# Attention pipeline rescheduled: row maxima run half a step later, and the bank-7 transposes and combined-head work move to new slots

A Trainium2 kernel in raw Bass, reviewed for correctness before it was run.

## The reference

~~~python
import numpy as np
import jax
import jax.numpy as jnp
def _softmax(x, axis=-1):
    return jax.nn.softmax(x, axis=axis)
def _gelu(x):
    return jax.nn.gelu(x, approximate=True)
def _silu(x):
    return jax.nn.silu(x)
def _sigmoid(x):
    return jax.nn.sigmoid(x)
def _layernorm(x, axis=-1, eps=1e-05):
    m = jnp.mean(x, axis=axis, keepdims=True)
    v = jnp.var(x, axis=axis, keepdims=True)
    return (x - m) / jnp.sqrt(v + eps)
def _scatter_add(tgt, idx, src, axis=0):
    return tgt.at[idx].add(src)
def _segment_sum(src, seg, n):
    return jax.ops.segment_sum(src, seg, n)
kernel_name = 'mk_macaron_d1_jaxref_r8_591c04'
def setup_inputs(seed: int=0):
    np.random.seed(seed)
    _w = jnp.asarray
    def _L0_attn_setup():
        import math
        import jax, jax.numpy as jnp
        import numpy as np
        PI = math.pi
        PHI = (1 + math.sqrt(5)) / 2
        B, T, D, H = (4, 128, 128, 16)
        DH = D // H
        def _chamber_beta_init(n_heads, layer_depth=0.5):
            lo = layer_depth * 0.5
            hi = 0.5 + layer_depth * 0.5
            frac = np.arange(n_heads) / max(n_heads - 1, 1)
            depth = lo + frac * (hi - lo)
            return (0.5 + 0.2 * (1.0 - 2.0 * depth)).astype(np.float32)
        key = jax.random.key(seed)
        ks = jax.random.split(key, 10)
        s = 0.02
        x = jax.random.normal(ks[0], (B, T, D), dtype=jnp.float32)
        Wa = jax.random.normal(ks[1], (D, H), jnp.float32) * s
        ba = jnp.zeros((H,), jnp.float32)
        We = jax.random.normal(ks[2], (D, H), jnp.float32) * s
        be = jnp.zeros((H,), jnp.float32)
        Wi = jax.random.normal(ks[3], (D, D), jnp.float32) * s
        Wo = jax.random.normal(ks[4], (D, D), jnp.float32) * s
        Wv = jax.random.normal(ks[5], (D, D), jnp.float32) * s
        Wout = jax.random.normal(ks[6], (D, D), jnp.float32) * s
        chi = jnp.ones((H,), jnp.float32)
        beta_p = jnp.asarray(_chamber_beta_init(H))
        iv_p = jnp.full((H,), 0.5, jnp.float32)
        ov_p = jnp.full((H,), 0.5, jnp.float32)
        return {'x': x, 'Wa': Wa, 'ba': ba, 'We': We, 'be': be, 'Wi': Wi, 'Wo': Wo, 'Wv': Wv, 'Wout': Wout, 'chi': chi, 'beta_p': beta_p, 'iv_p': iv_p, 'ov_p': ov_p}
    _L0_attn_in = _L0_attn_setup()
    def _L0_ffn_setup():
        import jax, jax.numpy as jnp
        import numpy as np
        B, S, D = (4, 512, 128)
        E, I = (8, 256)
        CAPACITY = 2
        K = max(1, int(S / E * CAPACITY))
        key = jax.random.key(seed)
        k1, k2, k3, k4, k5 = jax.random.split(key, 5)
        x = jax.random.normal(k1, (B, S, D), dtype=jnp.float32)
        gate_w = jax.random.normal(k2, (D, E), dtype=jnp.float32) * 0.006
        Wg = jax.random.normal(k3, (E, D, I), dtype=jnp.float32) * 0.02
        Wu = jax.random.normal(k4, (E, D, I), dtype=jnp.float32) * 0.02
        Wd = jax.random.normal(k5, (E, I, D), dtype=jnp.float32) * 0.02
        return {'x': x, 'gate_w': gate_w, 'Wg': Wg, 'Wu': Wu, 'Wd': Wd}
    _L0_ffn_in = _L0_ffn_setup()
    _d = {'L0_attn_x': _L0_attn_in['x'], 'L0_attn_Wa': _L0_attn_in['Wa'], 'L0_attn_ba': _L0_attn_in['ba'], 'L0_attn_We': _L0_attn_in['We'], 'L0_attn_be': _L0_attn_in['be'], 'L0_attn_Wi': _L0_attn_in['Wi'], 'L0_attn_Wo': _L0_attn_in['Wo'], 'L0_attn_Wv': _L0_attn_in['Wv'], 'L0_attn_Wout': _L0_attn_in['Wout'], 'L0_attn_chi': _L0_attn_in['chi'], 'L0_attn_beta_p': _L0_attn_in['beta_p'], 'L0_attn_iv_p': _L0_attn_in['iv_p'], 'L0_attn_ov_p': _L0_attn_in['ov_p'], 'L0_ffn_gate_w': _L0_ffn_in['gate_w'], 'L0_ffn_Wg': _L0_ffn_in['Wg'], 'L0_ffn_Wu': _L0_ffn_in['Wu'], 'L0_ffn_Wd': _L0_ffn_in['Wd']}
    _x0 = _d['L0_attn_x']
    _d['L0_attn_x'] = jax.random.normal(jax.random.fold_in(jax.random.key(seed), 1), (4, 512, 128), dtype=_x0.dtype)
    del _x0
    return _d
def reference(L0_attn_x, L0_attn_Wa, L0_attn_ba, L0_attn_We, L0_attn_be, L0_attn_Wi, L0_attn_Wo, L0_attn_Wv, L0_attn_Wout, L0_attn_chi, L0_attn_beta_p, L0_attn_iv_p, L0_attn_ov_p, L0_ffn_gate_w, L0_ffn_Wg, L0_ffn_Wu, L0_ffn_Wd):
    def _L0_attn_ref(x, Wa, ba, We, be, Wi, Wo, Wv, Wout, chi, beta_p, iv_p, ov_p):
        import math
        import jax, jax.numpy as jnp
        import numpy as np
        PI = math.pi
        PHI = (1 + math.sqrt(5)) / 2
        B, T, D, H = (4, 128, 128, 16)
        DH = D // H
        def _chamber_beta_init(n_heads, layer_depth=0.5):
            lo = layer_depth * 0.5
            hi = 0.5 + layer_depth * 0.5
            frac = np.arange(n_heads) / max(n_heads - 1, 1)
            depth = lo + frac * (hi - lo)
            return (0.5 + 0.2 * (1.0 - 2.0 * depth)).astype(np.float32)
        Bb, Tt, Dd = x.shape
        Hh = Wa.shape[1]
        dh = Dd // Hh
        scale = math.sqrt(dh)
        aperture = jax.nn.sigmoid(x @ Wa + ba)
        expression = jax.nn.sigmoid(x @ We + be)
        inner = (x @ Wi).reshape(Bb, Tt, Hh, dh).transpose(0, 2, 1, 3)
        outer = (x @ Wo).reshape(Bb, Tt, Hh, dh).transpose(0, 2, 1, 3)
        alignment = jnp.einsum('bhqd,bhkd->bhqk', inner, outer) / scale
        attn_align = jax.nn.softmax(alignment, axis=-1)
        attn = attn_align * aperture.transpose(0, 2, 1)[..., :, None] * expression.transpose(0, 2, 1)[..., None, :]
        attn = attn / (attn.sum(axis=-1, keepdims=True) + 1e-08)
        v = (x @ Wv).reshape(Bb, Tt, Hh, dh).transpose(0, 2, 1, 3)
        converged = jnp.einsum('bhqk,bhkd->bhqd', attn, v)
        beta = jax.nn.sigmoid(beta_p)[None, :, None, None]
        iv = jax.nn.sigmoid(iv_p)[None, :, None, None]
        ov = jax.nn.sigmoid(ov_p)[None, :, None, None]
        angle = PI * beta
        ca, sa = (jnp.cos(angle), jnp.sin(angle))
        x_in = converged * iv
        half = dh // 2
        xr, xi = (x_in[..., :half], x_in[..., half:])
        chambered = jnp.concatenate([xr * ca - xi * sa, xr * sa + xi * ca], axis=-1) * ov
        rotated = chambered * jnp.tanh(chi)[None, :, None, None]
        combined = rotated.transpose(0, 2, 1, 3).reshape(Bb, Tt, Dd)
        return combined @ Wout
    def _L0_ffn_ref(x, gate_w, Wg, Wu, Wd):
        import jax, jax.numpy as jnp
        import numpy as np
        B, S, D = (4, 512, 128)
        E, I = (8, 256)
        CAPACITY = 2
        K = max(1, int(S / E * CAPACITY))
        logits = jnp.einsum('bsd,de->bse', x, gate_w)
        affinity = jax.nn.softmax(logits, axis=-1)
        affinity_T = jnp.transpose(affinity, (0, 2, 1))
        gating, index = jax.lax.top_k(affinity_T, K)
        b_idx = jnp.arange(x.shape[0])[:, None, None]
        x_sel = x[b_idx, index]
        g = jnp.einsum('bekd,edi->beki', x_sel, Wg)
        u = jnp.einsum('bekd,edi->beki', x_sel, Wu)
        h = jax.nn.silu(g) * u
        out = jnp.einsum('beki,eid->bekd', h, Wd)
        contrib = out * gating[..., None]
        x_out = jnp.zeros_like(x).at[b_idx, index].add(contrib)
        return x_out
    x = L0_attn_x
    x = x + 0.5 * _L0_ffn_ref(_layernorm(x, axis=-1), L0_ffn_gate_w, L0_ffn_Wg, L0_ffn_Wu, L0_ffn_Wd)
    x = x + _L0_attn_ref(_layernorm(x, axis=-1), L0_attn_Wa, L0_attn_ba, L0_attn_We, L0_attn_be, L0_attn_Wi, L0_attn_Wo, L0_attn_Wv, L0_attn_Wout, L0_attn_chi, L0_attn_beta_p, L0_attn_iv_p, L0_attn_ov_p)
    x = x + 0.5 * _L0_ffn_ref(_layernorm(x, axis=-1), L0_ffn_gate_w, L0_ffn_Wg, L0_ffn_Wu, L0_ffn_Wd)
    return x
_drawn_inputs = setup_inputs
def setup_inputs(seed=0):
    import zlib
    import numpy as np
    out = dict(_drawn_inputs(seed))
    spreads = {'L0_attn_ba': (0.0, 2.0),
     'L0_attn_be': (0.0, 0.8),
     'L0_attn_chi': (1.0, 0.6),
     'L0_attn_iv_p': (0.5, 0.6),
     'L0_attn_ov_p': (0.5, 0.6)}
    factors = {'L0_attn_Wa': 64.0,
     'L0_attn_We': 8.0,
     'L0_attn_Wi': 8.0,
     'L0_attn_Wo': 8.0,
     'L0_attn_Wv': 8.0,
     'L0_attn_Wout': 8.0,
     'L0_attn_beta_p': 8.0,
     'L0_ffn_gate_w': 8.0,
     'L0_ffn_Wg': 8.0,
     'L0_ffn_Wu': 8.0,
     'L0_ffn_Wd': 8.0}
    for name, (base, spread) in spreads.items():
        noise = np.random.default_rng([zlib.crc32(name.encode()), seed]).standard_normal(out[name].shape)
        drawn = base * np.exp(spread * noise) if base else spread * noise
        out[name] = jnp.asarray(drawn.astype(out[name].dtype))
    for name, factor in factors.items():
        out[name] = (out[name] * factor).astype(out[name].dtype)
    return out
~~~

## The kernel before

This version passed the check below.

Parts that the change does not touch are left out, as marked.

~~~python
import math
from contextlib import ExitStack
import concourse.bass as bass
from concourse import mybir
P = 128
F32 = mybir.dt.float32
F32R = mybir.dt.float32r
F16 = mybir.dt.float16
BF16 = mybir.dt.bfloat16
U32 = mybir.dt.uint32
I32 = mybir.dt.int32
ALU = mybir.AluOpType
ACT = mybir.ActivationFunctionType
AX = mybir.AxisListType
LOWEST = -3.0e38
LN_EPS = 1e-5
SUM_EPS = 1e-8
class Steps:
    def __init__(self, eng, sem, turn=0, per=0):
        self.eng, self.sem, self.before, self.n, self.per = eng, sem, turn * per, 0, per
    def did(self, ins):
        self.n += 1
# ... lines 23 to 27 left out
def macaron_block(nc, x_in, Wa, ba, We, be, Wi, Wo, Wv, Wout, chi, beta_p, iv_p, ov_p, gate_w, Wg, Wu, Wd, out):
    B, S, D = x_in.shape
    H = Wa.shape[1]
    DH = D // H
    E, _, I = Wg.shape
    K = max(1, int(S / E * 2))
    C = S // P
    CL = C // 2
    T = B * C
    BE = B * E
    MI = I // P
    G = 4
    HG = H // G
    PARTS = 4
    ROWS = PARTS * DH
    TILE = P // 2
    MAX_ROW = TILE - 1
    PAIRS = HG // 2
    VW = 32
    SCORE_SCALE = 1.0 / math.sqrt(DH)
    assert D == P and K == P and S == 512 and DH == 8 and H == 16 and MI == 2 and E == 8 and BE == 32
    with ExitStack() as ctx:
        def sb(name, shape, dt=F32):
            return ctx.enter_context(nc.sbuf_tensor(name, shape, dt))
        def sem(name):
            return ctx.enter_context(nc.semaphore(name))
# ... lines 54 to 139 left out
        parts_dram = nc.dram_tensor("parts_dram", [2, B, H, DH, PARTS, S], F32, kind="Internal").ap()
        k_rows_dram = nc.dram_tensor("k_rows_dram", [TILE - ROWS, G * PAIRS * S], F32, kind="Internal").ap()
        ps = ctx.enter_context(nc.psum_tensor("ps", [P, 8, 512], F32))
# ... lines 143 to 152 left out
        def by(n, name):
            return [sem(f"{name}{i}") for i in range(n)]
        dve_norm, var_ready, std_ready = by(3, "dve_norm"), by(3, "var_ready"), by(3, "std_ready")
        xn_ready, xn_turned, xnT_ready = by(3, "xn_ready"), by(3, "xn_turned"), by(3, "xnT_ready")
# ... lines 157 to 175 left out
        scattered, moeT_ready = by(2, "scattered"), by(2, "moeT_ready")
        moe_turned, x_added = by(2, "moe_turned"), by(2, "x_added")
        qk_projected, qk_hi_ready, qk_lo_ready = sem("qk_projected"), sem("qk_hi_ready"), sem("qk_lo_ready")
        hi_stored, lo_stored = ([by(2, f"{name}_stored{u}_") for u in range(2)] for name in ("hi", "lo"))
        vae_projected, vae_ready = sem("vae_projected"), sem("vae_ready")
        gate_exp_ready, gate_one_ready, gates_ready = sem("gate_exp_ready"), sem("gate_one_ready"), sem("gates_ready")
        swap_ready, wout_swapped, dve_rot, act_rot, rot_ready = (
            sem("swap_ready"), sem("wout_swapped"), sem("dve_rot"), sem("act_rot"), sem("rot_ready"))
        stacks_loaded, max_rows_loaded = by(G, "stacks_loaded"), by(G, "max_rows_loaded")
        max_scores_ready = sem("max_scores_ready")
        max_taken = sem("max_taken")
        max_turned, max_rows_ready = sem("max_turned"), sem("max_rows_ready")
        scores_ready = sem("scores_ready")
        probs_ready = sem("probs_ready")
        probs_used = sem("probs_used")
        values_ready = sem("values_ready")
        heads_copied = sem("heads_copied")
        heads_turned = sem("heads_turned")
        dve_heads = sem("dve_heads")
        heads_normed = sem("heads_normed")
        combined_turned, combinedT_ready = sem("combined_turned"), sem("combinedT_ready")
        attention_out, x_attended = sem("attention_out"), sem("x_attended")
        RING = 3
        head_starts = [(hidden_ready[l], MI) for l in range(2)] + [(weighted_ready[l], 1) for l in range(2)] + [
            (scatter_done[l], 2) for l in range(2)] + [
            (max_taken, RING), (scores_ready, 1), (probs_ready, RING), (probs_used, C), (heads_copied, 1),
            (heads_turned, 2), (heads_normed, 1)]
        MAX_UNITS = HG * C
        EXP_UNITS = C * HG
        STACK_DMAS = 2 * 2 * 16
        def ring_bank(step, u):
            return (MAX_UNITS * step + u) % RING
        def max_unit(u):
            return u // HG, (u + 1) % HG
        def ring_wait(n, step, u, first_step):
            return n * MAX_UNITS + (u + 1 + (RING - 1 if step == first_step and u == 0 else 0))
        TURN_BANK, OUT_BANK = (0, 0, 0, 4), (1, 1, 1, 5)
        HEADS_AT, TURN_AT = 3, 4
        NORM_AT = 9
        def after(i, o, per, more=0):
            return i * (2 * per) + (per * o + more)
        def pick_bank(n):
            return 2 + 2 * (n % 3)
        block = ctx.enter_context(nc.Block())
        @block.sync
        def _(sp):
            for b in range(B):
                sp.dma_start(x[:, b * C:(b + 1) * C, :], x_in[b].rearrange("(c p) d -> p c d", p=P)).then_inc(x_loaded[b], 16)
            sp.dma_start(gate_sb[:], gate_w).then_inc(gate_loaded, 16)
            def load_expert(l, e, u):
                sp.dma_start(w_gu[:, u:u + 1, 0, :], Wg.rearrange("e d i -> d e i")[:, bass.ds(e, 1), :]).then_inc(expert_loaded[l][u], 16)
                sp.dma_start(w_gu[:, u:u + 1, 1, :], Wu.rearrange("e d i -> d e i")[:, bass.ds(e, 1), :]).then_inc(expert_loaded[l][u], 16)
                sp.dma_start(wd_sb[:, u:u + 1], Wd.rearrange("e (m p) d -> p e m d", p=P)[:, bass.ds(e, 1)]).then_inc(expert_loaded[l][u], 16)
            load_expert(0, 0, 0)
            load_expert(0, 1, 1)
            for dst, src in ((wi_sb[:], Wi), (wo_sb[:], Wo), (wvae_sb[:, 0:D], Wv), (wvae_sb[:, D:D + H], Wa),
                             (wvae_sb[:, D + H:], We), (wout_sb[:], Wout),
                             (bias_row[:, D:D + H], ba.rearrange("(a h) -> a h", a=1).broadcast_to([P, H])),
                             (bias_row[:, D + H:], be.rearrange("(a h) -> a h", a=1).broadcast_to([P, H]))):
                sp.dma_start(dst, src).then_inc(attn_weights_loaded, 16)
            for n, param in enumerate((beta_p, iv_p, ov_p, chi)):
                each_row = param.rearrange("(h r a) -> h r a", r=1, a=1).broadcast_to([H, DH, 1])
                sp.dma_start(head_params[:, n:n + 1], each_row).then_inc(attn_weights_loaded, 16)
            sp.wait_ge(consts_made, 7)
            quarter_rows = k_rows_dram.rearrange("r (q n t) -> (r q) n t", q=4, t=S // 2)
            sp.dma_start(quarter_rows, zeros[:].bitcast(F32).unsqueeze(1).broadcast_to([P, 4, S // 2])).then_inc(k_rows_stored, 16)
            sp.wait_ge(k_rows_stored, 16)
            sp.wait_ge(ones_row_made, 1)
            sp.dma_start(k_rows_dram[TILE - ROWS - 1:TILE - ROWS].rearrange("r (a t) -> r a t", t=64),
                         ones_row[:].unsqueeze(1).broadcast_to([1, G * PAIRS * S // 64, 64])).then_inc(k_rows_stored, 16)
            def load_experts(l):
                with sp.Fori(1, E // 2) as i:
                    for u in range(2):
# ... lines 249 to 251 left out
            def store_parts(b):
                for half, (parts, ready, stored) in enumerate(((part_hi, qk_hi_ready, hi_stored), (part_lo, qk_lo_ready, lo_stored))):
                    for qk in range(2):
                        blocks = parts_dram[qk, b].rearrange("h d (m n) t -> m n (h d) t", m=2)
                        sp.wait_ge(ready, 2 * b + qk + 1)
                        twice = blocks[half] if qk == 0 else blocks[:, half]
                        sp.dma_start(twice.rearrange("n r t -> r n t"),
                                     parts[:, b % 2, qk, :].bitcast(F32).unsqueeze(1).broadcast_to([P, 2, S])).then_inc(stored[b % 2][qk], 16)
            def load_stacks(b, g):
                for qk, stack in enumerate((q_stack, k_stack)):
                    rows = parts_dram[qk].rearrange("b (g pp jj) d a t -> g jj b (d a) pp t", g=G, pp=PAIRS)
                    for jj in range(2):
                        sp.dma_start(stack[TILE * jj:TILE * jj + ROWS, g].bitcast(F32),
                                     rows[g, jj, bass.ds(b, 1)].squeeze(0)).then_inc(stacks_loaded[g], 16)
            def load_max_rows(n, g):
                sp.wait_ge(max_rows_ready, n + 1)
# ... lines 268 to 309 left out
        def _(pool):
# ... lines 311 to 344 left out
            def affinity_parts(l):
# ... lines 346 to 349 left out
                sources = (aff, rest[:, 0], rest[:, 1])
                done = 0
                for n in range(3):
                    for cl in range(CL):
                        last = nc.gpsimd.tensor_copy(parts[:, cl, :, :, 2 + n], sources[n][:, cl])
                        last.then_inc(pool_facts[l] if n < 2 else facts_ready[l], 1)
                    if n < 2:
                        done += CL
                        pool.wait_ge(pool_facts[l], done)
                        for cl in range(CL):
                            nc.gpsimd.tensor_tensor(rest[:, n, cl], sources[n][:, cl], parts[:, cl, :, :, 2 + n], ALU.subtract).then_inc(pool_facts[l], 1)
                        done += CL
                        pool.wait_ge(pool_facts[l], done)
            def split_weights(l):
                def split(i, o):
# ... lines 365 to 379 left out
            def extend_values(b):
                for g in range(G):
                    if not isinstance(b, int):
                        pool.wait_ge(probs_used, b * (C * G) + (C * (g - G) + 2 * C))
                    heads = slice(g * HG, (g + 1) * HG)
# ... lines 385 to 395 left out
        def _(act):
# ... lines 397 to 415 left out
            def route(l):
# ... lines 417 to 422 left out
                for n in range(2 * B):
                    b, first = n // 2, 4 * (n % 2)
                    act.wait_ge(gathered[l], n + 1)
                    for k, picked in enumerate((picked_hi, picked_lo)):
                        nc.scalar.copy(picked[:, first:first + 4, b, :],
                                       ps[:, pick_bank(n) + k, :].rearrange("p (e s) -> p e s", e=4)).then_inc(picked_ready[l], 1)
            def experts(l):
# ... lines 430 to 481 left out
            def copy_heads(n, slot):
                act.wait_ge(probs_used, n * C + 2 * C)
                act.wait_ge(heads_turned, n + 1)
                nc.scalar.copy(heads_out[:, slot, :], ps[:, 6, :]).then_inc(heads_copied, 1)
            def attend(b, step, has_before, has_next):
                n, g = b * G + step, step % G
                for u in range(EXP_UNITS):
                    act.wait_ge(scores_ready, n * EXP_UNITS + (u + 2))
                    if u % HG == 0:
                        act.wait_ge(probs_used, n * C + (u // HG + 1))
                    nc.scalar.activation(probs[:, u // HG, u % HG, :], ps[:, RING + ring_bank(step, u), :],
                                         ACT.Exp, scale=SCORE_SCALE).then_inc(probs_ready, 1)
                    if u == 2 and has_next:
                        copy_max_rows(n + 1, (g + 1) % 2)
                    if u == HEADS_AT and has_before:
                        copy_heads(n - 1, (g - 1) % 2)
            attend(0, 0, False, True)
            with act.Fori(0, B - 1) as b:
                for step in range(1, G + 1):
                    attend(b, step, True, True)
            for step in range(1, G):
                attend(B - 1, step, True, step < G - 1)
            for b in range(B - 1):
                root(2, b)
# ... lines 506 to 514 left out
        def _(dve):
# ... lines 516 to 530 left out
            def rotation_angles(steps):
# ... lines 532 to 535 left out
                for s in range(2):
                    nc.vector.tensor_copy(swapped[:, :, s], straight[:, :, 1 - s]).then_inc(swap_ready, 1)
                steps.did(nc.vector.tensor_scalar(row_i[:, 1:2], row_i[:, 0:1], 4, None, ALU.bitwise_and))
                dve.wait_ge(act_rot, 2)
                steps.did(nc.vector.tensor_scalar(hp[:, 0:3], hp[:, 0:3], 1.0, None, ALU.add))
                steps.settle()
                steps.did(nc.vector.tensor_scalar(hp[:, 15:16], row_i[:, 1:2], -0.5, 1.0, ALU.mult, ALU.add))
# ... lines 543 to 548 left out
                steps.settle()
                nc.vector.tensor_scalar(hp[:, 9:10], hp[:, 7:8], math.pi / 2, None, ALU.add).then_inc(rot_ready, 1)
            def rotation_rows(steps):
                steps.did(nc.vector.tensor_tensor(hp[:, 12:13], hp[:, 5:6], hp[:, 6:7], ALU.mult))
# ... lines 553 to 559 left out
                steps.did(nc.vector.tensor_tensor(hp[:, 14:15], hp[:, 14:15], hp[:, 15:16], ALU.mult))
                steps.did(nc.vector.tensor_scalar(w_rot[:], wout_sb[:], hp[:, 13:14], None, ALU.mult))
                steps.settle()
                dve.wait_ge(wout_swapped, 1)
# ... lines 564 to 632 left out
            def experts(l):
                def make_place(i, o):
                    u = o % 2
                    dve.wait_ge(scatter_done[l], after(i, o, 1, 1))
                    for b in range(B):
                        nc.vector.tensor_scalar(place[:, u, b, :], token_row[:], indexT[:, b, bass.ds(2 * i + o, 1)], None,
                                                ALU.is_equal).then_inc(place_ready[l], 1)
                def gate_times_up(i, o):
# ... lines 641 to 660 left out
                gate_times_up(0, 1)
                weigh(0, 0, before=False)
                make_place(0, 1)
                with dve.Fori(0, E // 2 - 1) as i:
# ... lines 665 to 669 left out
            def add_moe(l, b):
                dve.wait_ge(moe_turned[l], b + 1)
                xs = x[:, b * C:(b + 1) * C, :].rearrange("p c d -> p (c d)")
                nc.vector.tensor_tensor(xs, xs, ps[:, 4 + b, :], ALU.add).then_inc(x_added[l], 1)
            def take_max(n, step, u):
                g = step % G
                qt, j = max_unit(u)
                dve.wait_ge(max_scores_ready, n * MAX_UNITS + (u + 1))
                col = 2 * (j % 2) + j // 2
                nc.vector.tensor_reduce(neg_max[:, g, col, qt:qt + 1], ps[:, ring_bank(step, u), :], AX.X, ALU.max, negate=True).then_inc(max_taken, 1)
            def take_maxima(n, units):
                for u in units:
                    take_max(n, n, u)
            steps = Steps(dve, dve_norm[0])
            for b in range(B):
# ... lines 685 to 691 left out
            def split_qk_lo(b):
                for qk in range(2):
                    dve.wait_ge(qk_hi_ready, 2 * b + qk + 1)
                    if b >= 2:
                        dve.wait_ge(lo_stored[b % 2][qk], 16 * (b // 2))
                    nc.vector.tensor_tensor(part_lo[:, b % 2, qk, :], ps[:, 4 + qk, :], part_hi[:, b % 2, qk, :].bitcast(F32),
                                            ALU.subtract).then_inc(qk_lo_ready, 1)
            def add_bias(b):
                for w in range(2):
                    n = 2 * b + w
                    dve.wait_ge(vae_projected, n + 1)
                    nc.vector.tensor_tensor(vae[:, 2 * n:2 * n + 2, :], ps[:, 6 + w, 0:2 * (D + 2 * H)].rearrange("p (t f) -> p t f", t=2),
                                            bias_row[:].unsqueeze(1).broadcast_to([P, 2, D + 2 * H]), ALU.add).then_inc(vae_ready, 1)
            steps = Steps(dve, dve_norm[1])
            add_moe(0, 0)
            for b in range(B):
                dve.wait_ge(x_added[0], b + 1)
                norm_stats(1, b, steps)
                if b < B - 1:
                    add_moe(0, b + 1)
                    norm_apply(1, b, steps)
                if b == B - 2:
                    split_qk_lo(0)
            norm_apply(1, B - 1, steps)
            dve.wait_ge(attention_consts, 1)
            add_bias(0)
            split_qk_lo(1)
            add_bias(1)
            split_qk_lo(2)
            add_bias(2)
            take_maxima(0, range(MAX_UNITS))
            split_qk_lo(3)
            take_maxima(1, range(MAX_UNITS // 2))
            add_bias(3)
            take_maxima(1, range(MAX_UNITS // 2, MAX_UNITS))
            dve.wait_ge(gate_exp_ready, 1)
            nc.vector.tensor_scalar(gate_one, gate_exp, 1.0, None, ALU.add).then_inc(gate_one_ready, 1)
            dve.wait_ge(gate_one_ready, 1)
            nc.vector.reciprocal(expression[:], gate_one[:, :, H:]).then_inc(gates_ready, 1)
            nc.vector.tensor_scalar(z_weight[:], gate_one[:, :, 0:H], SUM_EPS, None, ALU.mult).then_inc(gates_ready, 1)
            dve.wait_ge(gates_ready, 2)
            def norm_heads(b, g, steps, between=lambda: None):
                n = b * G + g
                dve.wait_ge(heads_turned, n + 3)
                o = ps[:, 7, :].rearrange("p (c j w) -> p c j w", c=C, j=HG)
                zw = z_weight[:, bass.ds(b * C, C), g * HG:(g + 1) * HG]
                steps.did(nc.vector.tensor_tensor(den_a[:], o[:, :, :, DH + 1], zw, ALU.mult))
                between()
                steps.settle()
                steps.did(nc.vector.tensor_tensor(den_b[:], o[:, :, :, DH], den_a[:], ALU.add))
                between()
                steps.settle()
                steps.did(nc.vector.reciprocal(den_r[:], den_b[:]))
                between()
                steps.settle()
                dst = combined[:, bass.ds(b * C, C), g * HG * DH:(g + 1) * HG * DH].rearrange("p c (j d) -> p c j d", j=HG)
                nc.vector.tensor_tensor(dst, o[:, :, :, 0:DH], den_r[:].unsqueeze(3).broadcast_to([P, C, HG, DH]),
                                        ALU.mult).then_inc(heads_normed, 1)
            def attend(b, step, steps, has_max):
                n = b * G + step
                units = iter(range(MAX_UNITS) if has_max else ())
                def take(count):
                    for _ in range(count):
                        u = next(units, None)
                        if u is not None:
                            take_max(n + 2, step + 2, u)
                take(NORM_AT)
                if step > 0:
                    norm_heads(b, step - 1, steps, lambda: take(1))
                take(MAX_UNITS)
            attend(0, 0, None, True)
            with dve.Fori(0, B - 1) as b:
                steps = Steps(dve, dve_heads, b, 3 * G)
                for step in range(1, G + 1):
                    attend(b, step, steps, True)
                steps.end_turn()
            def copy_combined(b):
                dve.wait_ge(combined_turned, b + 1)
                nc.vector.tensor_copy(combinedT[:, b, :], ps[:, TURN_BANK[b], :]).then_inc(combinedT_ready, 1)
            def add_attention(b):
                dve.wait_ge(attention_out, b + 1)
                xs = x[:, b * C:(b + 1) * C, :].rearrange("p c d -> p (c d)")
                nc.vector.tensor_tensor(xs, xs, ps[:, OUT_BANK[b], :], ALU.add).then_inc(x_attended, 1)
                dve.wait_ge(x_attended, b + 1)
                norm_stats(2, b, norm_steps)
            steps = Steps(dve, dve_heads, B - 1, 3 * G)
            norm_steps = Steps(dve, dve_norm[2])
            attend(B - 1, 1, steps, True)
            copy_combined(0)
            add_attention(0)
            copy_combined(1)
            norm_heads(B - 1, 1, steps)
            add_attention(1)
            copy_combined(2)
            add_attention(2)
            norm_heads(B - 1, 2, steps)
            norm_apply(2, 0, norm_steps)
            norm_heads(B - 1, 3, steps)
            copy_combined(3)
            norm_apply(2, 1, norm_steps)
            add_attention(3)
            norm_apply(2, 2, norm_steps)
            norm_apply(2, 3, norm_steps)
            route(1)
            experts(1)
            for b in range(B):
                add_moe(1, b)
        @block.tensor
        def _(pe):
            def chunk(c):
                return slice(c * P, (c + 1) * P)
            def turn_xn(n, b):
                for c in range(C):
                    pe.wait_ge(xn_ready[n], C * b + c + 1)
                    last = nc.tensor.transpose(ps[:, b, chunk(c)], xn[:, C * b + c, :], ident[:])
                last.then_inc(xn_turned[n], 1)
            def logits(l, b):
                pe.wait_ge(xnT_ready[2 * l], b + 1)
                for c in range(C):
                    col = ((c % CL * 2 + c // CL) * B + b) * E
                    last = nc.tensor.matmul(ps[:, 4, col:col + E], xnT[:, b, chunk(c)], gate_sb[:], start=True, stop=True)
                last.then_inc(logits_ready[l], 1)
            def route(l):
                pe.wait_ge(affinity_ready[l], 1)
                for cl in range(CL):
                    last = nc.tensor.transpose(ps[0:2 * BE, 5, chunk(cl)], affinity[:, cl].rearrange("p h b e -> p (h b e)"), ident[:])
                last.then_inc(affinity_turned[l], 1)
                if l == 0:
                    pe.wait_ge(swap_ready, 2)
                    pe.wait_ge(attn_weights_loaded, 16 * 12)
# ... lines 822 to 827 left out
                nc.tensor.matmul(before[:, :, 0:1], earlier[:], marks[:, :, 0:1], start=True, stop=True, skip_group_check=True)
                nc.tensor.matmul(before[:, :, 1:C + 1], ones[:], marks[:], start=True, stop=False, skip_group_check=True)
                nc.tensor.matmul(before[:, :, 1:C], earlier[:], marks[:, :, 1:C], start=False, stop=False, skip_group_check=True)
                for lag in range(2, C + 1):
                    last = nc.tensor.matmul(before[:, :, lag:C + 1], ones[:], marks[:, :, 0:C + 1 - lag], start=False, stop=lag == C, skip_group_check=True)
                last.then_inc(marks_counted[l], 1)
                if l == 0:
# ... lines 835 to 854 left out
            def experts(l):
                pe.wait_ge(picked_ready[l], 4 * B)
                def gate_up(i, o):
# ... lines 858 to 860 left out
                    def product(bank, k, cols):
                        nc.tensor.matmul(ps[:, bank, :], w_hi[:, u, k, cols], tokens_hi, start=True, stop=False)
                        nc.tensor.matmul(ps[:, bank, :], w_hi[:, u, k, cols], tokens_lo, start=False, stop=False)
                        nc.tensor.matmul(ps[:, bank, :], w_lo[:, u, k, cols], tokens_hi, start=False, stop=True).then_inc(gate_up_done[l], 1)
                    for m in range(MI):
                        cols = slice(m * P, (m + 1) * P)
                        if m == 1 and o > 0:
                            pe.wait_ge(down_copied[l], after(i, o, 1))
                        product(4 + 2 * m, 0, cols)
# ... lines 870 to 884 left out
                def scatter(i, o, final):
# ... lines 886 to 888 left out
                    for b in range(B):
                        nc.tensor.matmul(ps[:, b, :], wy_hi[:, u, b, :], place[:, u, b, :], start=False, stop=False, skip_group_check=True)
                        last = nc.tensor.matmul(ps[:, b, :], wy_lo[:, u, b, :], place[:, u, b, :], start=False, stop=final, skip_group_check=True)
                        if final:
                            last.then_inc(scattered[l], 1)
                    if not final:
                        last.then_inc(scatter_done[l], 1)
                gate_up(0, 0)
# ... lines 897 to 902 left out
                with pe.Fori(0, E // 2 - 1) as i:
                    for o in (1, 2):
                        down(i, o)
                        gate_up(i, o + 1)
                        turn_down(i, o)
                        scatter(i, o - 1, False)
                down(0, E - 1)
                turn_down(0, E - 1)
                scatter(0, E - 2, False)
                scatter(0, E - 1, True)
                pe.wait_ge(weighted_ready[l], E + 1)
# ... lines 914 to 928 left out
                pe.wait_ge(xnT_ready[1], b + 1)
                if b == 0:
                    pe.wait_ge(x_added[0], 2)
                for qk, w in enumerate((wi_sb, wo_sb)):
                    if b > 0:
                        pe.wait_ge(qk_lo_ready, 2 * (b - 1) + qk + 1)
                    nc.tensor.matmul(ps[:, 4 + qk, :], w[:], xnT[:, b, :], start=True, stop=True).then_inc(qk_projected, 1)
            def project_vae(b):
                pe.wait_ge(xnT_ready[1], b + 1)
                if b == 0:
                    pe.wait_ge(x_added[0], B)
                for w in range(2):
                    if b > 0:
                        pe.wait_ge(vae_ready, 2 * (b - 1) + w + 1)
                    if b == 3 and w == 1:
                        pe.wait_ge(max_rows_ready, 1)
                    for c in range(2):
                        f = slice(c * (D + 2 * H), (c + 1) * (D + 2 * H))
                        last = nc.tensor.matmul(ps[:, 6 + w, f], xnT[:, b, chunk(2 * w + c)], wvae_sb[:], start=True, stop=True)
                    last.then_inc(vae_projected, 1)
            turn_xn(1, 0)
            project_qk(0)
            turn_xn(1, 1)
            turn_xn(1, 2)
            project_vae(0)
            project_qk(1)
            project_vae(1)
            turn_xn(1, 3)
            project_qk(2)
            project_vae(2)
            def max_scores(n, step, u):
                g = step % G
                qt, j = max_unit(u)
                rows, pp = slice(TILE * (j % 2), TILE * (j % 2) + MAX_ROW), j // 2
                pe.wait_ge(max_taken, ring_wait(n, step, u, 3))
                nc.tensor.matmul(ps[:, ring_bank(step, u), :], q_stack[rows, g, pp, chunk(qt)], k_stack[rows, g, pp, :],
                                 start=True, stop=True).then_inc(max_scores_ready, 1)
            def turn_max(n, g, normed):
                pe.wait_ge(max_taken, n * MAX_UNITS + (MAX_UNITS + RING))
                if normed is not None:
                    pe.wait_ge(heads_normed, normed)
                of_heads = neg_max[:, g].rearrange("p h c -> p (h c)")
                nc.tensor.transpose(ps[0:HG * C, 7, 0:P], of_heads, ident[:]).then_inc(max_turned, 1)
            def scores(n, step, u):
                g, c, j = step % G, u // HG, u % HG
                pe.wait_ge(probs_ready, ring_wait(n, step, u, 1))
                rows, pp = slice(TILE * (j % 2), TILE * (j % 2) + TILE), j // 2
                nc.tensor.matmul(ps[:, RING + ring_bank(step, u), :], k_stack[rows, g, pp, chunk(c)], q_stack[rows, g, pp, :],
                                 start=True, stop=True).then_inc(scores_ready, 1)
            def products(n, g, c):
                pe.wait_ge(probs_ready, n * EXP_UNITS + (HG * c + HG + RING))
                if c == 0:
                    pe.wait_ge(values_ready, 2 * n + 2)
                    pe.wait_ge(heads_copied, n + 1)
                for j in range(HG):
                    last = nc.tensor.matmul(ps[32 * j:32 * j + 32, 6, :], v_ext[:, g, c, j, :], probs[:, c, j, :],
                                            start=(c == 0), stop=(c == C - 1))
                last.then_inc(probs_used, 1)
            def turn_heads(n, g, rows):
                pe.wait_ge(heads_copied, n + 2)
                pe.wait_ge(max_rows_ready, rows)
                pe.wait_ge(heads_normed, n + 1)
                for qt in range(C):
                    last = nc.tensor.transpose(ps[:, 7, chunk(qt)], heads_out[:, g % 2, chunk(qt)], ident[:])
                last.then_inc(heads_turned, 1)
            def attend(b, step, first=False, last_batch=False):
                g, n = step % G, b * G + step
                pe.wait_ge(max_rows_loaded[g], (b + step // G) * 32 + 32)
                has_max = not last_batch or step < 2
                if has_max:
                    pe.wait_ge(stacks_loaded[(g + 2) % G], (b + (step + 2) // G) * STACK_DMAS + STACK_DMAS)
                has_next = not last_batch or step < G - 1
                for k in range(MAX_UNITS // 2):
                    scores(n, step, 2 * k)
                    if has_max:
                        max_scores(n + 2, step + 2, 2 * k)
                    scores(n, step, 2 * k + 1)
                    if has_max:
                        max_scores(n + 2, step + 2, 2 * k + 1)
                    if k == 0 and has_next:
                        turn_max(n + 1, (g + 1) % G, None if first else n)
                    if last_batch and step > 1:
                        done = 2 * (step - 2) + k // 4
                        if k % 4 == 0 and done < B - 1:
                            turn_combined(done)
                        if k % 4 == 2 and done < B - 1:
                            project_out(done)
                    if k == 1 and not first:
                        products(n - 1, (g - 1) % G, C - 1)
                    if k in (3, 5, 7):
                        products(n, g, k // 2 - 1)
                    if not first and k == TURN_AT:
                        turn_heads(n - 1, g - 1, n + (2 if has_next else 1))
            def first_maxima(n, units):
                pe.wait_ge(stacks_loaded[n], STACK_DMAS)
                for u in units:
                    max_scores(n, n, u)
            pe.wait_ge(xnT_ready[1], B)
            pe.wait_ge(k_rows_filled, 32)
            first_maxima(0, range(RING))
            project_qk(3)
            first_maxima(0, range(RING, MAX_UNITS))
            pe.wait_ge(vae_ready, 2 * 3)
            turn_max(0, 0, None)
            first_maxima(1, range(MAX_UNITS // 2))
            project_vae(3)
            first_maxima(1, range(MAX_UNITS // 2, MAX_UNITS))
            pe.wait_ge(vae_ready, 2 * B)
            pe.wait_ge(qk_lo_ready, 2 * B)
            attend(0, 0, first=True)
            with pe.Fori(0, B - 1) as b:
                for step in range(1, G + 1):
                    attend(b, step)
            def turn_combined(b):
                pe.wait_ge(heads_normed, G * (b + 1) + 1)
                if 0 < b < B - 1:
                    pe.wait_ge(combinedT_ready, b)
                for c in range(C):
                    last = nc.tensor.transpose(ps[:, TURN_BANK[b], chunk(c)], combined[:, C * b + c, :], ident[:])
                last.then_inc(combined_turned, 1)
            def project_out(b):
                pe.wait_ge(combinedT_ready, b + 1)
                if 0 < b < B - 1:
                    pe.wait_ge(x_attended, b)
                for c in range(C):
                    last = nc.tensor.matmul(ps[:, OUT_BANK[b], chunk(c)], combinedT[:, b, chunk(c)], w_rot[:], start=True, stop=True)
                last.then_inc(attention_out, 1)
            for step in range(1, G):
                attend(B - 1, step, last_batch=True)
            products(B * G - 1, G - 1, C - 1)
            turn_heads(B * G - 1, G - 1, B * G)
            turn_xn(2, 0)
            turn_combined(3)
            project_out(3)
            turn_xn(2, 1)
            pe.wait_ge(x_attended, B)
            logits(1, 0)
            turn_xn(2, 2)
            logits(1, 1)
            turn_xn(2, 3)
            logits(1, 2)
# ... lines 1070 to 1072 left out
_INS = ["L0_attn_x", "L0_attn_Wa", "L0_attn_ba", "L0_attn_We", "L0_attn_be", "L0_attn_Wi", "L0_attn_Wo", "L0_attn_Wv",
        "L0_attn_Wout", "L0_attn_chi", "L0_attn_beta_p", "L0_attn_iv_p", "L0_attn_ov_p", "L0_ffn_gate_w", "L0_ffn_Wg",
        "L0_ffn_Wu", "L0_ffn_Wd"]
_OUTS = [((4, 512, 128), "float32")]
def kernel(**inputs):
# ... lines 1078 to 1080 left out
    from concourse.bass_utils import run_bass_kernel_spmd as _run
    nc = _bacc.Bacc("TRN2", target_bir_lowering=False, num_devices=1)
    arrays, args = {}, []
    for name in _INS:
        a = _np.ascontiguousarray(inputs[name])
        arrays[f"in_{name}_dram"] = a
        args.append(nc.dram_tensor(f"in_{name}_dram", a.shape, _mybir.dt.from_np(a.dtype), kind="ExternalInput").ap())
    for i, (shape, dtype) in enumerate(_OUTS):
        dt = _mybir.dt.from_np(_np.dtype(dtype))
        args.append(nc.dram_tensor(f"out_{i}_dram", shape, dt, kind="ExternalOutput").ap())
    macaron_block(nc, *args)
    r = _run(nc, [arrays], core_ids=[0])
    got = tuple(r.results[0][f"out_{i}_dram"] for i in range(len(_OUTS)))
    return got[0]
~~~

## The change

The change shifts the row-maximum stream by half a step. Beside each step's score matmuls, TensorE now computes the second half of the next step's maxima and then the first half of the step after that. This takes eight maxima out of the prologue and delays the need for the stacks two steps ahead. Head transposes, maximum transposes, head normalisation and the last batch's output projections get new slots to match.

~~~diff
--- before.py
+++ after.py
@@ -206,13 +206,19 @@
         def ring_bank(step, u):
             return (MAX_UNITS * step + u) % RING
         def max_unit(u):
             return u // HG, (u + 1) % HG
-        def ring_wait(n, step, u, first_step):
-            return n * MAX_UNITS + (u + 1 + (RING - 1 if step == first_step and u == 0 else 0))
+        def ring_wait(n, step, u, first_step, first=0):
+            return n * MAX_UNITS + (u + 1 + (RING - 1 if step == first_step and u == first else 0))
         TURN_BANK, OUT_BANK = (0, 0, 0, 4), (1, 1, 1, 5)
-        HEADS_AT, TURN_AT = 3, 4
-        NORM_AT = 9
+        HEADS_AT, TURN_AT, TURN_MAX_AT = 3, 2, 4
+        NORM_AT = 6
+        LATE = MAX_UNITS // 2
+        TURN_COMBINED_AT = {(2, 5): 0, (3, 0): 1, (3, 4): 2}
+        PROJECT_AT = {(2, 7): 0, (3, 2): 1, (3, 6): 2}
+        def units_beside(n, step, late=True, early=True):
+            return ([(n + 1, step + 1, u) for u in range(LATE, MAX_UNITS)] if late else []) + (
+                [(n + 2, step + 2, u) for u in range(LATE)] if early else [])
         def after(i, o, per, more=0):
             return i * (2 * per) + (per * o + more)
         def pick_bank(n):
             return 2 + 2 * (n % 3)
@@ -722,9 +728,8 @@
             take_maxima(0, range(MAX_UNITS))
             split_qk_lo(3)
             take_maxima(1, range(MAX_UNITS // 2))
             add_bias(3)
-            take_maxima(1, range(MAX_UNITS // 2, MAX_UNITS))
             dve.wait_ge(gate_exp_ready, 1)
             nc.vector.tensor_scalar(gate_one, gate_exp, 1.0, None, ALU.add).then_inc(gate_one_ready, 1)
             dve.wait_ge(gate_one_ready, 1)
             nc.vector.reciprocal(expression[:], gate_one[:, :, H:]).then_inc(gates_ready, 1)
@@ -746,25 +751,25 @@
                 steps.settle()
                 dst = combined[:, bass.ds(b * C, C), g * HG * DH:(g + 1) * HG * DH].rearrange("p c (j d) -> p c j d", j=HG)
                 nc.vector.tensor_tensor(dst, o[:, :, :, 0:DH], den_r[:].unsqueeze(3).broadcast_to([P, C, HG, DH]),
                                         ALU.mult).then_inc(heads_normed, 1)
-            def attend(b, step, steps, has_max):
+            def attend(b, step, steps, early=True):
                 n = b * G + step
-                units = iter(range(MAX_UNITS) if has_max else ())
+                units = iter(units_beside(n, step, early=early))
                 def take(count):
                     for _ in range(count):
-                        u = next(units, None)
-                        if u is not None:
-                            take_max(n + 2, step + 2, u)
+                        unit = next(units, None)
+                        if unit is not None:
+                            take_max(*unit)
                 take(NORM_AT)
                 if step > 0:
                     norm_heads(b, step - 1, steps, lambda: take(1))
                 take(MAX_UNITS)
-            attend(0, 0, None, True)
+            attend(0, 0, None)
             with dve.Fori(0, B - 1) as b:
                 steps = Steps(dve, dve_heads, b, 3 * G)
                 for step in range(1, G + 1):
-                    attend(b, step, steps, True)
+                    attend(b, step, steps)
                 steps.end_turn()
             def copy_combined(b):
                 dve.wait_ge(combined_turned, b + 1)
                 nc.vector.tensor_copy(combinedT[:, b, :], ps[:, TURN_BANK[b], :]).then_inc(combinedT_ready, 1)
@@ -775,17 +780,17 @@
                 dve.wait_ge(x_attended, b + 1)
                 norm_stats(2, b, norm_steps)
             steps = Steps(dve, dve_heads, B - 1, 3 * G)
             norm_steps = Steps(dve, dve_norm[2])
-            attend(B - 1, 1, steps, True)
+            attend(B - 1, 1, steps)
+            attend(B - 1, 2, steps, early=False)
             copy_combined(0)
             add_attention(0)
             copy_combined(1)
-            norm_heads(B - 1, 1, steps)
             add_attention(1)
+            norm_heads(B - 1, 2, steps)
             copy_combined(2)
             add_attention(2)
-            norm_heads(B - 1, 2, steps)
             norm_apply(2, 0, norm_steps)
             norm_heads(B - 1, 3, steps)
             copy_combined(3)
             norm_apply(2, 1, norm_steps)
@@ -959,9 +964,9 @@
             def max_scores(n, step, u):
                 g = step % G
                 qt, j = max_unit(u)
                 rows, pp = slice(TILE * (j % 2), TILE * (j % 2) + MAX_ROW), j // 2
-                pe.wait_ge(max_taken, ring_wait(n, step, u, 3))
+                pe.wait_ge(max_taken, ring_wait(n, step, u, 2, LATE))
                 nc.tensor.matmul(ps[:, ring_bank(step, u), :], q_stack[rows, g, pp, chunk(qt)], k_stack[rows, g, pp, :],
                                  start=True, stop=True).then_inc(max_scores_ready, 1)
             def turn_max(n, g, normed):
                 pe.wait_ge(max_taken, n * MAX_UNITS + (MAX_UNITS + RING))
@@ -993,33 +998,34 @@
                 last.then_inc(heads_turned, 1)
             def attend(b, step, first=False, last_batch=False):
                 g, n = step % G, b * G + step
                 pe.wait_ge(max_rows_loaded[g], (b + step // G) * 32 + 32)
-                has_max = not last_batch or step < 2
-                if has_max:
-                    pe.wait_ge(stacks_loaded[(g + 2) % G], (b + (step + 2) // G) * STACK_DMAS + STACK_DMAS)
-                has_next = not last_batch or step < G - 1
+                late, early = not last_batch or step < G - 1, not last_batch or step < 2
+                has_next = late
+                units = iter(units_beside(n, step, late, early))
+                def max_product():
+                    unit = next(units, None)
+                    if unit is not None:
+                        max_scores(*unit)
                 for k in range(MAX_UNITS // 2):
+                    if k == LATE // 2 and early:
+                        pe.wait_ge(stacks_loaded[(g + 2) % G], (b + (step + 2) // G) * STACK_DMAS + STACK_DMAS)
                     scores(n, step, 2 * k)
-                    if has_max:
-                        max_scores(n + 2, step + 2, 2 * k)
+                    max_product()
                     scores(n, step, 2 * k + 1)
-                    if has_max:
-                        max_scores(n + 2, step + 2, 2 * k + 1)
-                    if k == 0 and has_next:
+                    max_product()
+                    if not first and k == TURN_AT:
+                        turn_heads(n - 1, g - 1, n + 1)
+                    if k == TURN_MAX_AT and has_next:
                         turn_max(n + 1, (g + 1) % G, None if first else n)
-                    if last_batch and step > 1:
-                        done = 2 * (step - 2) + k // 4
-                        if k % 4 == 0 and done < B - 1:
-                            turn_combined(done)
-                        if k % 4 == 2 and done < B - 1:
-                            project_out(done)
+                    if last_batch and (step, k) in TURN_COMBINED_AT:
+                        turn_combined(TURN_COMBINED_AT[step, k])
+                    if last_batch and (step, k) in PROJECT_AT:
+                        project_out(PROJECT_AT[step, k])
                     if k == 1 and not first:
                         products(n - 1, (g - 1) % G, C - 1)
                     if k in (3, 5, 7):
                         products(n, g, k // 2 - 1)
-                    if not first and k == TURN_AT:
-                        turn_heads(n - 1, g - 1, n + (2 if has_next else 1))
             def first_maxima(n, units):
                 pe.wait_ge(stacks_loaded[n], STACK_DMAS)
                 for u in units:
                     max_scores(n, n, u)
@@ -1031,9 +1037,8 @@
             pe.wait_ge(vae_ready, 2 * 3)
             turn_max(0, 0, None)
             first_maxima(1, range(MAX_UNITS // 2))
             project_vae(3)
-            first_maxima(1, range(MAX_UNITS // 2, MAX_UNITS))
             pe.wait_ge(vae_ready, 2 * B)
             pe.wait_ge(qk_lo_ready, 2 * B)
             attend(0, 0, first=True)
             with pe.Fori(0, B - 1) as b:
~~~

## The check

The check is the build for the chip, then a run in the instruction-level simulator with its race detector on. The run must end, and the outputs must be finite and agree with the reference within bounds. The ways it can end:

A. it passes
B. a data race: two accesses to the same memory (SBUF, PSUM or DRAM) that nothing orders, a PSUM bank conflict among them
C. a semaphore race: a wait that different increments can meet, or an increment or clear that is not ordered with a wait and can change what the wait sees
D. deadlock or hang: instructions wait on each other for ever, whether the build finds the cycle, the simulator stops, or the run times out
E. NaN or inf turns up in an output or on the way
F. wrong values: finite, but they differ from the reference by more than the check allows
G. a read of memory that was never written or still holds another tile's data, or an access out of bounds
H. the build refuses the kernel: no space, an operand or instruction that the hardware rules do not allow, or a check of the builder such as low-precision accumulation
I. the chip stops the program with an error

## The review, before the run

**Order and counts of the maxima.** `units_beside` yields (n+1, 8..15) and then (n+2, 0..7). After `first_maxima(0, …)` and the first half of unit 1, the global sequence has no gap. VectorE draws from the same helper, and the last batch agrees: step 1 has both halves, step 2 only the late half, step 3 none. Safe.

**Ring banks 0–2.** The loop's last early unit is step 6, u=7: (96+7)%3 = 1. The next trip opens with step 2, u=8: 40%3 = 1, the same bank at once. `ring_wait(n, step, u, 2, LATE)` adds RING-1 exactly there, so everything earlier has been taken. Safe.

**Stacks.** The `stacks_loaded` wait moves to k=4, where the first early unit is issued, with its value unchanged. Safe.

**Last batch, banks 0 and 1.** The first `turn_combined` is at (2,5), after `turn_max(15)` at (2,4) has waited for every maximum. VectorE's new tail order matches (3,0), (3,2), (3,4), (3,6). Safe.

**TensorE against ScalarE over `max_turned`: the least trustworthy place.** `turn_max(n + 1, …)` moves from k=0 to `TURN_MAX_AT` = 4. ScalarE is not changed. It still runs `if u == 2 and has_next: copy_max_rows(n + 1, (g + 1) % 2)` between exp 2 and exp 3. That helper's body is not shown, but it produces the rows for n+1 from bank 7, so it has to wait on `max_turned` for `turn_max(n+1)`.

Trace `attend(0, 0, first=True)`:
- `probs_ready` starts at RING = 3. After exps 0, 1 and 2 it is 6.
- ScalarE then enters `copy_max_rows(1, …)` and waits for the second `max_turned`. Exp 3 is behind it in the same in-order stream.
- TensorE passes k=0..2: `scores` u=5 needs `probs_ready` ≥ 6.
- At k=3, `scores` u=6 needs `ring_wait(0, 0, 6, 1)` = 7. The value is 6.
- `turn_max(1, …)` is at k=4, behind that wait in TensorE's program.

ScalarE waits for `turn_max(1)`, and TensorE cannot reach it without exp 3. VectorE cannot help: maximum (1,14) is issued only after `scores` u=6. No other instruction raises `probs_ready` or `max_turned`. In the old schedule `turn_max` at k=0 needed no exp beyond the ring's start, so the copy at u=2 was reachable.

Later steps would have a second cycle. `turn_heads(n - 1, …)` at k=2 waits for `copy_heads`, which ScalarE runs at `HEADS_AT` = 3, also behind the blocked copy.

**Bank 7, later and masked by the stall.** The order inside a step is now `turn_heads(n-1)`, then `turn_max(n+1)`. The latter overwrites columns 0:128 of bank 7, so it needs `norm_heads(n-1)` finished. `heads_normed` starts at 1, so that is ≥ n+1, but the argument is still `None if first else n`, which covers only n-2.

The `max_taken` wait does not cover it either. With `NORM_AT` = 6, unit 15 is taken after `den_b`, before the reciprocal and the final multiply that reads `o`. That is an unordered read and write in one bank, which the Trainium skill's PSUM page describes as a bank collision. It first matters in step 1, which the run does not reach.

**Other operands.** Shapes, dtypes and stack rows are unchanged. Max products still read 63 rows, so the later load of row 63 does not touch them. `turn_heads` now waits for `max_rows_ready` ≥ n+1, which is right for the new order. Numerics are unchanged.

The wait values are all legal and the streams are ordinary, so the build should succeed. The simulator should stop in the first attention step, with TensorE, ScalarE and VectorE all waiting.

Chances: A 2%, B 5%, C 1%, D 89%, E 0%, F 1%, G 1%, H 1%, I 0%.

Forecast: D.

## The result

The version deadlocked.

~~~text
DeadlockException: Deadlock detected!
simulate(): machine quiescent with 25 timeline(s) still parked — deadlock:
  core 0 I-169: parked on SemWait { wait: SyncWait { sync_type: semaphore, id: 241, ant_name: Some("max_rows_ready"), wait_mode: sem_ge_imm, wait_value: Some(2), wait_reg: None }, receive_overhead_ns: 0 }
  core 0 I-2005: parked on SemWait { wait: SyncWait { sync_type: semaphore, id: 238, ant_name: Some("max_scores_ready"), wait_mode: sem_ge_imm, wait_value: Some(31), wait_reg: None }, receive_overhead_ns: 7 }
  core 0 I-2007: parked on DeviceAcquire { device: Engine { engine: DVE, component: WAIT_STAGE }, role: OTHER, parts: DeviceParts { mask: 65535, mode: 0 } }
  core 0 I-2009: parked on DeviceAcquire { device: Engine { engine: DVE, component: WAIT_STAGE }, role: OTHER, parts: DeviceParts { mask: 65535, mode: 0 } }
  core 0 I-2011: parked on DeviceAcquire { device: Engine { engine: DVE, component: WAIT_STAGE }, role: OTHER, parts: DeviceParts { mask: 65535, mode: 0 } }
  core 0 I-2013: parked on DeviceAcquire { device: Engine { engine: DVE, component: WAIT_STAGE }, role: OTHER, parts: DeviceParts { mask: 65535, mode: 0 } }
  core 0 I-2015: parked on DeviceAcquire { device: Engine { engine: DVE, component: WAIT_STAGE }, role: OTHER, parts: DeviceParts { mask: 65535, mode: 0 } }
  core 0 I-2017: parked on DeviceAcquire { device: Engine { engine: DVE, component: WAIT_STAGE }, role: OTHER, parts: DeviceParts { mask: 65535, mode: 0 } }
  core 0 I-2019: parked on DeviceAcquire { device: Engine { engine: DVE, component: WAIT_STAGE }, role: OTHER, parts: DeviceParts { mask: 65535, mode: 0 } }
  core 0 I-2021: parked on DeviceAcquire { device: Engine { engine: DVE, component: WAIT_STAGE }, role: OTHER, parts: DeviceParts { mask: 65535, mode: 0 } }
  core 0 I-3566: parked on DeviceAcquire { device: Engine { engine: PE, component: WAIT_STAGE }, role: OTHER, parts: DeviceParts { mask: 65535, mode: 0 } }
  core 0 I-3566: parked on SemWait { wait: SyncWait { sync_type: semaphore, id: 243, ant_name: Some("probs_ready"), wait_mode: sem_ge_imm, wait_value: Some(7), wait_reg: None }, receive_overhead_ns: 29 }
  core 0 I-3568: parked on DeviceAcquire { device: Engine { engine: PE, component: WAIT_STAGE }, role: OTHER, parts: DeviceParts { mask: 65535, mode: 0 } }
  core 0 I-3570: parked on DeviceAcquire { device: Engine { engine: PE, component: WAIT_STAGE }, role: OTHER, parts: DeviceParts { mask: 65535, mode: 0 } }
  core 0 I-3572: parked on DeviceAcquire { device: Engine { engine: PE, component: WAIT_STAGE }, role: OTHER, parts: DeviceParts { mask: 65535, mode: 0 } }
[cut]
~~~

## The repair

A later version passed the same check. Against the failing version:

~~~diff
--- before.py
+++ after.py
@@ -491,19 +491,19 @@
                 nc.scalar.copy(heads_out[:, slot, :], ps[:, 6, :]).then_inc(heads_copied, 1)
             def attend(b, step, has_before, has_next):
                 n, g = b * G + step, step % G
                 for u in range(EXP_UNITS):
                     act.wait_ge(scores_ready, n * EXP_UNITS + (u + 2))
                     if u % HG == 0:
                         act.wait_ge(probs_used, n * C + (u // HG + 1))
                     nc.scalar.activation(probs[:, u // HG, u % HG, :], ps[:, RING + ring_bank(step, u), :],
                                          ACT.Exp, scale=SCORE_SCALE).then_inc(probs_ready, 1)
-                    if u == 2 and has_next:
+                    if u == 2 * TURN_MAX_AT + 2 and has_next:
                         copy_max_rows(n + 1, (g + 1) % 2)
                     if u == HEADS_AT and has_before:
                         copy_heads(n - 1, (g - 1) % 2)
             attend(0, 0, False, True)
             with act.Fori(0, B - 1) as b:
                 for step in range(1, G + 1):
                     attend(b, step, True, True)
             for step in range(1, G):
                 attend(B - 1, step, True, step < G - 1)
@@ -1010,19 +1010,19 @@
                     if k == LATE // 2 and early:
                         pe.wait_ge(stacks_loaded[(g + 2) % G], (b + (step + 2) // G) * STACK_DMAS + STACK_DMAS)
                     scores(n, step, 2 * k)
                     max_product()
                     scores(n, step, 2 * k + 1)
                     max_product()
                     if not first and k == TURN_AT:
                         turn_heads(n - 1, g - 1, n + 1)
                     if k == TURN_MAX_AT and has_next:
-                        turn_max(n + 1, (g + 1) % G, None if first else n)
+                        turn_max(n + 1, (g + 1) % G, None if first else n + 1)
                     if last_batch and (step, k) in TURN_COMBINED_AT:
                         turn_combined(TURN_COMBINED_AT[step, k])
                     if last_batch and (step, k) in PROJECT_AT:
                         project_out(PROJECT_AT[step, k])
                     if k == 1 and not first:
                         products(n - 1, (g - 1) % G, C - 1)
                     if k in (3, 5, 7):
                         products(n, g, k // 2 - 1)
             def first_maxima(n, units):
~~~

## Which parts matter

Each of these was run through the same check:

- only the part of the repair at lines 500 to 500 (from `if u == 2 and has_next:`) of the failing version: failed with a data race ("PsumBankConflict: PSUM bank conflict (core 0): DVE READ(ps) and the earlier PE WRITE(ps) both use PSUM bank 7, partitions 0-31, and nothing orders them: the earlier instruction is PE instruction #605 and engine DVE is only synchronized with PE instructions through #602. Two engines may not access one 2048-byte PSUM bank within the same 32-partition quadrant at the same time, reads included and whether or not their bytes overlap (here partitions 0-15 on PE and 0-127 on DVE): the bank is one single-ported RAM per partition and the hardware does not arbitra")
- only the part of the repair at lines 1019 to 1019 (from `turn_max(n + 1, (g + 1) % G, None if first else n)`) of the failing version: deadlocked, as before

## Why

**The fault.** TensorE's transpose of the row maxima moved, and ScalarE's copy of its result did not. Take each engine's order inside `attend(0, 0, …)`.

- ScalarE runs exp 0, exp 1 and exp 2, then `if u == 2 and has_next:` leads to `copy_max_rows(1, …)`, and only then exp 3.
- TensorE runs k=0 to k=2 (`scores` u=0 to 5), then k=3 (`scores` u=6, maximum (1,14), `scores` u=7, maximum (1,15)). At k=4 come `scores` u=8 and u=9, and then `if k == TURN_MAX_AT and has_next:` leads to `turn_max(1, …)`.

`probs_ready` starts at `RING` = 3, so three exps bring it to 6. `scores` u=6 reuses the bank that exp 3 reads, and `ring_wait(0, 0, 6, 1)` is 7. TensorE therefore waits for exp 3. ScalarE holds exp 3 behind the copy, and the copy needs `turn_max(1)`, which stands behind `scores` u=6 in TensorE's program. Before the change `turn_max` stood at k=0, ahead of any score matmul that needs exp 3.

**How the message fits.** TensorE is parked on `probs_ready` with wait value 7. `products(0, 0, 0)` at the end of k=3 waits for 7 as well. VectorE tells them apart: it is parked on `max_scores_ready` 31 = 16 + 14 + 1, which is maximum (1,14). TensorE issues that after `scores` u=6 and before the products, so u=6 is the stuck one. The wait on `max_rows_ready` for 2 matches `sp.wait_ge(max_rows_ready, n + 1)` with n=1, which wants the rows that the copy has not made. VectorE and the sync engine are victims.

**The repair.** `if u == 2 * TURN_MAX_AT + 2 and has_next:` puts the copy after exp 10, when `probs_ready` is 14. `scores` u=8 and u=9 need 9 and 10, so TensorE reaches `turn_max` with no exp that stands behind the copy. The copy also now follows `copy_heads` at u=3. That removes the like cycle of later steps, where `turn_heads` at k=2 waits for `copy_heads`. Run alone, this line ended the deadlock and the run went on to a PSUM bank conflict. Run alone, the other line still deadlocked. So line 500 cures the deadlock, and line 1019 has no part in it.

**The second fault.** Line 1019 cures a separate race that the stall hid. `heads_normed` starts at 1, so waiting for n shows only that `norm_heads(n-2)` is finished. `turn_max(n + 1, …)` now follows `turn_heads(n - 1, …)` into bank 7 and may overwrite it while `norm_heads(n-1)` still reads. Its `max_taken` wait does not help. After `take(NORM_AT)` and the first two `between()` calls, unit 15 has been taken, but the final multiply that reads `o` has not run. Waiting for n+1 covers that read. It makes no new cycle: the third `between()` takes at most unit (n+2, 0), which TensorE issues at k=4 before `turn_max`. The conflict text agrees: bank 7, partitions 0-15 on PE and 0-127 on DVE. Both lines are real ordering, and the version with both passed.

**Not settled.** ScalarE's own parked wait is not in the printed part of the log, and the body of `copy_max_rows` is left out, so its wait for `turn_max` is inferred. The line-500 run supports it. The conflict message does not name the VectorE instruction; the final multiply is the one the waits leave unordered.

## On a chip

The deadlock would hang a chip too, since it is a cycle between in-order streams and semaphore values in the code; the Trainium skill's "Debugging Trainium Hangs" page lists an unsatisfiable set of semaphore waits among the causes of a hang. The race behind it could also do harm once the hang is gone: the skill's "PSUM — Partial Sum Buffer" page says that two engines in one bank and quadrant at once raise `PSUM_COLLISION` and that colliding reads mostly return wrong data. No run on a chip is shown.

## The review in hindsight

The review was right. The step that decided it was to trace the unchanged engine beside the moved instruction: `probs_ready` at 6 after exps 0 to 2, 7 needed by `scores` u=6, and `turn_max` at k=4 behind that wait. It also said that maximum (1,14) comes only after `scores` u=6, which is where VectorE was found parked.

One link was inferred, that `copy_max_rows` waits for `turn_max(n+1)`. The review said that the body was not shown and argued from what the copy must read. The run of line 500 alone supports it.

It also named the bank-7 race and the argument `None if first else n`, and put it after the deadlock because the run would not reach step 1. The run with only line 500 repaired then failed with a bank-7 conflict. No real flaw shows.

## What to carry to other kernels

When a producer moves to a later slot in one engine's stream, check where each consumer stands in the other in-order streams, including streams that the change leaves alone. Write down the ring's starting count plus the increments that can come before the blocked consumer, and compare it with every wait in front of the producer's new place. When the order of two writers of one PSUM bank is swapped, recompute which reader each wait value covers: the wait can stay legal and cover one turn too few, and a deadlock earlier in the run can hide that race.
